# A change to a kernel

A Trainium2 kernel in raw Bass. Each change is traced through the code before it is run; then its result is given, and at the end why.

## The inputs

From the reference program:

~~~python
kernel_name = 'mk_gnn_ffn_d1_gnn_r64_172ed7'
~~~

The reference program's inputs, by name, type and shape:

~~~text
x: float32 [128, 768]
src: int32 [4096]
dst: int32 [4096]
L0_gnn_W1: float32 [768, 6144]
L0_gnn_a_src1: float32 [8, 768]
L0_gnn_a_dst1: float32 [8, 768]
L0_gnn_b1: float32 [6144]
L0_gnn_W2: float32 [6144, 768]
L0_gnn_a_src2: float32 [1, 768]
L0_gnn_a_dst2: float32 [1, 768]
L0_gnn_b2: float32 [768]
L0_ffn_Wg: float32 [768, 8]
L0_ffn_bg: float32 [8]
L0_ffn_W1: float32 [8, 768, 3072]
L0_ffn_b1: float32 [8, 3072]
L0_ffn_W2: float32 [8, 3072, 768]
L0_ffn_b2: float32 [8, 768]
L0_ffn_Wv: float32 [768]
L0_ffn_bv: float32 []
L0_ffn_Wm: float32 [768]
L0_ffn_bm: float32 []
L0_ffn_Wo: float32 [2, 768]
L0_ffn_bo: float32 [768]
L0_ffn_bk_scale: float32 []
~~~

## The kernel

This version passes the check below. Parts that the changes do not touch are left out, as marked.

~~~python
import concourse.bass as bass
from concourse import mybir
from contextlib import ExitStack
P = 128
N = 128
D = 768
HEADS = 8
EDGES = 4096
EXPERTS = 8
HID = 3072
KT = D // P
HB = D // 2
QU = HID // D
CAP = 64
ROUNDS = EXPERTS
SLOTS = 8
GRAINS = 4
KEEP = 12
EPS = 1e-5
VMAX = 3.0
FCLAMP = 10.0
NEG = -1e30
FAR = 1e18
GROUP = 4
GNN_HALVES = 2 * 2 * HEADS
ROUND_HALVES = 2 * 2 * QU
UNITS = [("up", 0), ("up", 1), ("down", 0), ("up", 2), ("down", 1), ("up", 3), ("down", 2), ("down", 3)]
def gnn_moe_kernel(nc, x, src, dst, gw1, gas1, gad1, gb1, gw2, gas2, gad2, gb2,
                   wg, bg, w1, b1, w2, b2, wv, bv, wm, bm, wo, bo, bks, out):
    f32, f32r, bf16, i32 = mybir.dt.float32, mybir.dt.float32r, mybir.dt.bfloat16, mybir.dt.int32
    ALU, ACT = mybir.AluOpType, mybir.ActivationFunctionType
    AX = mybir.AxisListType.X
    V, S, G, T = nc.vector, nc.scalar, nc.gpsimd, nc.tensor
    ctx = ExitStack()
    with ctx:
        ctx.enter_context(nc.allow_non_contiguous_dma(reason="the gate's columns, 768 words each"))
        def sem(name):
            return ctx.enter_context(nc.semaphore(name))
        base = (nc.sbuf_base + 31) // 32 * 32
        ctx.enter_context(nc.sbuf_tensor("slab", [P, (nc.sbuf_usable_end - base - 64) // 4], f32))
        top = [base]
        def size(shape, dt):
            n = 2 if dt == bf16 else 4
            for s in shape[1:]:
                n *= s
            return (n + 31) // 32 * 32
        def place(name, shape, dt=f32):
            t = nc.alloc_sbuf_tensor_at(name, shape, dt, offset=top[0])
            top[0] += size(shape, dt)
            return t
        def region(tenants):
            first, end, got = top[0], top[0], []
            for tensors in tenants:
                top[0] = first
                got += [place(*t) for t in tensors]
                end = max(end, top[0])
            top[0] = end
            return got
        raw = place("raw", [P, SLOTS, 3, D])
        h_sb, whi, wlo = region([
            [("h_sb", [P, HEADS, D])],
            [("whi", [P, GRAINS, 3, HB], f32r), ("wlo", [P, GRAINS, 3, HB], f32r)]])
        (src_hot, dst_hot, eluT, gathered, upper, biased, active, hidden,
         y_sb, ffn, place_now, place_T) = region([
             [("src_hot", [P, 8, P], bf16), ("dst_hot", [P, 8, P], bf16)],
             [("eluT", [P, HEADS * KT, P])],
             [("gathered", [P, KT, P], f32r), ("upper", [P, 2, D]), ("biased", [P, KT, CAP]),
              ("active", [P, KT, CAP]), ("hidden", [P, 2, KT, P], f32r), ("y_sb", [P, D]),
              ("ffn", [P, D]), ("place_now", [P, P]), ("place_T", [P, P])]])
        rows, cf_d, cf_u, cf_t, v_row, alt, alt_i, g_rows = region([
            [("rows", [1, 2, D])],
            [("cf_d", [1, N, 4]), ("cf_u", [1, N + 1, 4]), ("cf_t", [1, 16]), ("v_row", [1, P]),
             ("alt", [1, 2, P]), ("alt_i", [1, P], i32), ("g_rows", [1, 6, P])]])
        att_rows, wo_rows, wv_rows = region([
            [("att_rows", [P, 2, 2, D])],
            [("wo_rows", [P, 2, D]), ("wv_rows", [P, D])]])
        att2_rows = place("att2_rows", [P, 2, D])
        bias_rows = place("bias_rows", [P, 2, D])
        x_sb = place("x_sb", [P, D])
        x1 = place("x1", [P, D])
        xc = place("xc", [P, D])
        xn = place("xn", [P, D])
# ... lines 83 to 91 left out
        free_i = place("free_i", [P, P], i32)
        part_i = place("part_i", [P, 1], i32)
        free_f = place("free_f", [P, P])
        part_f = place("part_f", [P, 1])
        ident = place("ident", [P, P])
# ... lines 97 to 100 left out
        ones = place("ones", [P, P])
# ... lines 102 to 112 left out
        bk_c = place("bk_c", [P, 1])
# ... lines 114 to 122 left out
        best8 = place("best8", [P, EXPERTS])
        rank = place("rank", [P, EXPERTS + 2])
        over = place("over", [P, EXPERTS])
        route_f = place("route_f", [P, 2])
        route = place("route", [P, 2], i32)
        score_row = place("score_row", [1, 2, P])
        top16 = place("top16", [1, 16])
        keep = place("keep", [P, 1])
        feats = place("feats", [P, 2])
        assert top[0] <= nc.sbuf_usable_end, (top[0], nc.sbuf_usable_end)
        ps = ctx.enter_context(nc.psum_tensor("ps", [P, 8, 512], f32))
        def col(i, n=1):
            return small[:, i:i + n]
        SUM, MEAN, VAR, RSTD, MX, SS, RS = 0, 1, 2, 3, 4, 12, 20
        TOPP, NEGZ, SCORE, THR, VCOL, SMAX, IDX = 28, 29, 30, 31, 32, 33, 34
        raw_in = [sem(f"raw_in{i}") for i in range(SLOTS)]
        used = sem("used")
        x_in, edges_in, small_in = sem("x_in"), sem("edges_in"), sem("small_in")
        row_in = sem("row_in")
        spread = sem("spread")
        iota_done, pool_ones = sem("iota_done"), sem("pool_ones")
        dve_step = sem("dve_step")
# ... lines 145 to 159 left out
                                                          sem("thr_ready"), sem("thr_done"))
        hi_ready, lo_ready, lo_pool = sem("hi_ready"), sem("lo_ready"), sem("lo_pool")
        upper_ready = sem("upper_ready")
        turned, biased_ready, gelu_done, hidden_ready = (sem("turned"), sem("biased_ready"),
                                                         sem("gelu_done"), sem("hidden_ready"))
        y_ready, scattered, ffn_added = sem("y_ready"), sem("scattered"), sem("ffn_added")
        place_ready, place_turned, place_T_ready = (sem("place_ready"), sem("place_turned"),
                                                    sem("place_T_ready"))
        gather_done, gathered_ready = sem("gather_done"), sem("gathered_ready")
        v_ready, v_turned, g_ready, g_turned = sem("v_ready"), sem("v_turned"), sem("g_ready"), sem("g_turned")
        cf_step = sem("cf_step")
        final_ready, out_done = sem("final_ready"), sem("out_done")
        def used_in(r, pos):
            return GRAINS * (2 * HEADS + 2 * QU * r + pos)
        def blocks(t):
            return t.rearrange("p (b c) -> p b c", b=2)
        block = ctx.enter_context(nc.Block())
        @block.sync
        def _(sp):
            def gnn_half(n):
                unit, half = n // 2, n % 2
                if unit < HEADS:
                    rows_ = gw1[half * 3 * P:(half + 1) * 3 * P, unit * D:(unit + 1) * D]
                else:
                    at = (unit - HEADS) * D + half * 3 * P
                    rows_ = gw2[at:at + 3 * P, :]
                return rows_.rearrange("(k p) c -> p k c", p=P)
# ... lines 187 to 213 left out
        def _(pool):
# ... lines 215 to 217 left out
            def fetch(i):
                for j in range(2):
                    pool.dma_start(rows[0:1, j, :], pairs[i][j]).then_inc(row_in, 16)
            G.iota(free_i[:, :], pattern=[[1, P]], base=0, channel_multiplier=0).then_inc(iota_done, 1)
            G.iota(part_i[:, :], pattern=[[0, 1]], base=0, channel_multiplier=1).then_inc(iota_done, 1)
            G.memset(half_pow[:, :], -0.5).then_inc(pool_ones, 1)
            fetch(0)
            pool.wait_ge(var_ready, 1)
            pool.wait_ge(pool_ones, 1)
            G.tensor_tensor(col(RSTD), col(VAR), half_pow[:, :], ALU.pow).then_inc(rstd_ready, 1)
            for i in range(len(pairs)):
                pool.wait_ge(row_in, 32 * (i + 1))
                if 2 <= i < HEADS:
                    pool.wait_ge(alpha_used, i - 1)
                if i < HEADS:
                    target = att_rows[:, i % 2, :, :]
                    n = 2
                else:
                    target = targets[i - HEADS]
                    if target is wo_rows:
                        pool.wait_ge(alpha_used, HEADS)
                    n = 1 if i == len(pairs) - 1 else 2
                    target = target[:, :].unsqueeze(1) if n == 1 else target[:, :, :]
                G.partition_broadcast(target.rearrange("p a c -> p (a c)"),
                                      rows[0:1, 0:n, :].rearrange("p a c -> p (a c)")).then_inc(spread, 1)
                if i + 1 < len(pairs):
                    pool.wait_ge(spread, i + 1)
                    fetch(i + 1)
            pool.wait_ge(var_ready, 2)
            G.tensor_tensor(col(RSTD), col(VAR), half_pow[:, :], ALU.pow).then_inc(rstd_ready, 1)
            def round_(r):
                for pos in range(2 * QU):
                    slot = (2 * pos + 1) % SLOTS
                    pool.wait_ge(hi_ready, GRAINS * (2 * QU * r + pos) + 4)
                    G.tensor_tensor(wlo[:, 3, :, :], raw[:, slot, :, HB:D], whi[:, 3, :, :].bitcast(f32),
                                    ALU.subtract).then_inc(lo_pool, 1)
            pool.wait_ge(route_ready, 1)
            rounds = pool.value_load(route[0:1, 0:1], min_val=ROUNDS, max_val=ROUNDS + 1)
            with pool.Fori(0, rounds) as r:
                round_(r)
        @block.scalar
        def _(act):
# ... lines 260 to 278 left out
            def take_head(h):
                act.wait_ge(used, GRAINS * (h + 1))
                b = 2 * (h % 2)
                S.copy(blocks(h_sb[:, h, :]), ps[:, b:b + 2, 0:HB]).then_inc(h_ready, 1)
            def exponents(a, n):
                act.wait_ge(att_shift, a + 1)
                S.activation(att_p[:, 0:n, :], att_e[:, 0:n, :], ACT.Exp).then_inc(att_exp, 1)
            def elu_exponent(k):
                act.wait_ge(elu_in, k + 1)
                S.activation(elu_e[:, k % 2, :, :], elu_e[:, k % 2, :, :], ACT.Exp).then_inc(elu_exp, 1)
# ... lines 289 to 299 left out
            for k in range(8, 16):
                elu_exponent(k)
            act.wait_ge(used, GRAINS * 2 * HEADS)
            S.copy(blocks(h2_sb[:, :]), ps[:, 0:2, 0:HB]).then_inc(h2_ready, 1)
            exponents(2, 1)
            act.wait_ge(gate_in, 1)
            S.activation(prob[:, :], prob[:, :], ACT.Exp)
            S.activation(col(SCORE), logit[:, EXPERTS:EXPERTS + 1], ACT.Exp, scale=-1.0).then_inc(gate_exp, 1)
            act.wait_ge(rank_done, 1)
            act.wait_ge(place_ready, 1)
            S.copy(hot_T[:, :], ps[0:EXPERTS, 7, 128:256]).then_inc(hot_T_ready, 1)
            def round_(r):
                def split_high(pos, grains):
                    for j in grains:
                        half, b = j // 2, j % 2
                        slot = (2 * pos + half) % SLOTS
                        if b == 0:
                            act.wait_ge(raw_in[slot], 16 * (GNN_HALVES // SLOTS + 2 * r + (2 * pos + half) // SLOTS + 1))
                        act.wait_ge(used, used_in(r, pos - 1) + j + 1)
                        S.copy(whi[:, j, :, :], raw[:, slot, :, b * HB:(b + 1) * HB]).then_inc(hi_ready, 1)
                def take_upper(q):
                    act.wait_ge(used, used_in(r, UNITS.index(("up", q)) + 1))
                    b = 2 * (q % 2)
                    S.copy(blocks(upper[:, q % 2, :]), ps[:, b:b + 2, 0:HB]).then_inc(upper_ready, 1)
                def gelu(q):
                    act.wait_ge(biased_ready, QU * r + q + 1)
                    S.activation(active[:, :, :], biased[:, :, :], ACT.Gelu_apprx_tanh).then_inc(gelu_done, 1)
                for pos, (kind, q) in enumerate(UNITS):
                    if kind == "up":
                        split_high(pos, range(GRAINS))
                        if q == 0:
                            act.wait_ge(place_turned, r + 1)
                            S.copy(place_T[:, :], ps[:, 5, HB:512]).then_inc(place_T_ready, 1)
                        if 1 <= q:
                            take_upper(q - 1)
                    else:
                        split_high(pos, range(2))
                        gelu(q)
                        split_high(pos, range(2, GRAINS))
                        if q == QU - 2:
                            take_upper(QU - 1)
                act.wait_ge(used, used_in(r, 2 * QU))
                S.copy(blocks(y_sb[:, :]), ps[:, 6:8, 0:HB]).then_inc(y_ready, 1)
            act.wait_ge(route_ready, 1)
            rounds = act.value_load(route[0:1, 0:1], min_val=ROUNDS, max_val=ROUNDS + 1)
            with act.Fori(0, rounds) as r:
                round_(r)
        @block.vector
        def _(dve):
            steps = [0]
            def step(ins):
                steps[0] += 1
                ins.then_inc(dve_step, 1)
                dve.wait_ge(dve_step, steps[0])
# ... lines 354 to 363 left out
            step(V.tensor_scalar(ident[:, :], free_f[:, :], part_f[:, :], None, ALU.is_equal))
            V.tensor_tensor(fold[:, :], ident[:, 0:CAP], ident[:, CAP:2 * CAP], ALU.add).then_inc(consts, 1)
            def normalise(source, i):
                step(V.tensor_scalar(col(MEAN), col(SUM), 1.0 / D, None, ALU.mult))
                step(V.tensor_scalar(xc[:, :], source[:, :], col(MEAN), None, ALU.subtract))
                step(V.tensor_tensor_reduce(out=xn[:, :], in0=xc[:, :], in1=xc[:, :], scale=1.0, scalar=0.0,
                                            op0=ALU.mult, op1=ALU.add, accum_out=col(SS)))
                V.tensor_scalar(col(VAR), col(SS), 1.0 / D, EPS, ALU.mult, ALU.add).then_inc(var_ready, 1)
                dve.wait_ge(rstd_ready, i)
                V.tensor_scalar(xn[:, :], xc[:, :], col(RSTD), None, ALU.mult).then_inc(xn_ready, 1)
            def take_xT(i):
                dve.wait_ge(xT_done, i)
                V.tensor_copy(xT[:, :, :].rearrange("p (b k) t -> p b (k t)", b=2),
                              ps[:, 5:7, 0:HB]).then_inc(xT_ready, 1)
# ... lines 378 to 394 left out
            def head_alpha(h):
                dve.wait_ge(h_ready, h + 1)
                dve.wait_ge(spread, h + 1)
                for j in range(2):
                    dot = V.tensor_tensor_reduce(out=xc[:, :], in0=h_sb[:, h, :], in1=att_rows[:, h % 2, j, :],
                                                 scale=1.0, scalar=0.0, op0=ALU.mult, op1=ALU.add,
                                                 accum_out=alpha[:, j, h:h + 1])
                    if j == 0:
                        step(dot)
                dot.then_inc(alpha_used, 1)
                dve.wait_ge(alpha_used, h + 1)
            def attention(a, n, dst_alpha, turned_at):
                R = ps[:, 4, 0:n * P].rearrange("p (h s) -> p h s", h=n)
# ... lines 408 to 413 left out
                step(V.reduce_max(col(MX, n), e, AX))
                V.tensor_tensor(e, e, col(MX, n).unsqueeze(2).to_broadcast(shape), ALU.subtract).then_inc(att_shift, 1)
                dve.wait_ge(att_exp, a + 1)
                step(V.tensor_tensor(p, p, counts[:, :].unsqueeze(1).to_broadcast(shape), ALU.mult))
                step(V.reduce_sum(col(SS, n), p, AX))
                step(V.reciprocal(col(RS, n), col(SS, n)))
                V.tensor_tensor(p, p, col(RS, n).unsqueeze(2).to_broadcast(shape), ALU.mult).then_inc(att_prob, 1)
                dve.wait_ge(att_turned, a + 1)
                V.tensor_copy(att_T[:, 0:n, :].rearrange("p h s -> p (h s)"), turned_at).then_inc(att_ready, 1)
            def elu(k):
# ... lines 424 to 428 left out
                step(V.tensor_tensor(y, ps[:, 5 + k % 2, 0:HB].rearrange("p (j t) -> p j t", j=3),
                                     gb1_T[:, 3 * k:3 * k + 3].unsqueeze(2).to_broadcast(shape), ALU.add))
                V.tensor_scalar(e, y, 0.0, None, ALU.min).then_inc(elu_in, 1)
                step(V.tensor_scalar(y, y, 0.0, None, ALU.max))
                if k % 8:
                    elu_out(k - 1)
            def elu_out(k):
                dve.wait_ge(elu_exp, k + 1)
                V.scalar_tensor_tensor(out=eluT[:, 3 * k:3 * k + 3, :], in0=elu_e[:, k % 2, :, :], scalar=-1.0,
                                       in1=elu_y[:, k % 2, :, :], op0=ALU.add, op1=ALU.add).then_inc(elu_ready, 1)
            for h in range(4):
                head_alpha(h)
            head_alpha(4)
            attention(0, GROUP, alpha[:, 1, 0:GROUP], ps[:, 4, 0:512])
            head_alpha(5)
            head_alpha(6)
            dve.wait_ge(bias_ready, 1)
            for k in range(4):
                elu(k)
            head_alpha(7)
            for k in range(4, 8):
                elu(k)
            elu_out(7)
            dve.wait_ge(spread, HEADS + 2)
            V.tensor_tensor(x1[:, :], x_sb[:, :], bias_rows[:, 0, :], ALU.add)
            attention(1, GROUP, alpha[:, 1, GROUP:2 * GROUP], ps[:, 4, 0:512])
# ... lines 455 to 457 left out
            dve.wait_ge(h2_ready, 1)
            dve.wait_ge(spread, HEADS + 1)
            for j in range(2):
                dot = V.tensor_tensor_reduce(out=xc[:, :], in0=h2_sb[:, :],
# ... lines 462 to 465 left out
            dot.then_inc(alpha_used, 1)
            dve.wait_ge(alpha_used, HEADS + 1)
            attention(2, 1, alpha2[:, 1, :], ps[:, 4, P:2 * P])
            dve.wait_ge(out2_done, 1)
# ... lines 470 to 475 left out
            step(V.reduce_max(col(SMAX), logit[:, 0:EXPERTS], AX))
            V.tensor_scalar(prob[:, :], logit[:, 0:EXPERTS], col(SMAX), None, ALU.subtract).then_inc(gate_in, 1)
            dve.wait_ge(gate_exp, 1)
            step(V.reduce_sum(col(SS), prob[:, :], AX))
# ... lines 480 to 484 left out
            step(V.tensor_reduce(col(IDX), best8[:, :], AX, ALU.min))
            V.tensor_scalar(hot[:, :], e8[:, :], col(IDX), None, ALU.is_equal).then_inc(onehot_ready, 1)
            dve.wait_ge(rank_done, 1)
            V.tensor_scalar(over[:, :], ps[:, 7, 24:32], float(CAP), None, ALU.is_gt)
# ... lines 489 to 491 left out
            V.tensor_scalar(place_now[:, :], slot_no[:, :, :].rearrange("p a j -> p (a j)"), rank[:, 0:1],
                            None, ALU.is_equal).then_inc(place_ready, 1)
            V.reduce_sum(route_f[:, 0:1], over[:, :], AX)
            step(V.tensor_tensor_reduce(out=best8[:, :], in0=over[:, :], in1=free_f[:, 0:EXPERTS], scale=1.0,
# ... lines 496 to 502 left out
            def take_gathered(r_done, bank):
                dve.wait_ge(gather_done, r_done)
                view = ps[:, bank, 0:HB].rearrange("p (k j) -> p k j", k=KT)
                V.tensor_copy(gathered[:, :, 0:CAP], view).then_inc(gathered_ready, 1)
                dve.wait_ge(gathered_ready, 2 * r_done - 1)
                V.tensor_tensor(gathered[:, :, CAP:P], view, gathered[:, :, 0:CAP].bitcast(f32),
                                ALU.subtract).then_inc(gathered_ready, 1)
            take_gathered(1, 6)
            step(V.tensor_tensor(b1_over[:, :, :], b1_T[:, 0:EXPERTS, :],
                                 over[:, :].unsqueeze(2).to_broadcast([P, EXPERTS, QU * KT]), ALU.mult))
            step(V.reduce_sum(b1_T[:, EXPERTS, :], b1_over[:, :, :].rearrange("p e j -> p j e"), AX))
            step(V.tensor_scalar(col(SCORE), col(SCORE), 1.0, None, ALU.add))
            V.reciprocal(col(SCORE), col(SCORE)).then_inc(score_ready, 1)
            dve.wait_ge(score_turned, 1)
            step(V.tensor_copy(score_row[:, 0, :], ps[0:1, 7, 256:384]))
            step(V.max(top16[:, 0:8], score_row[:, 0, :]))
            step(V.match_replace(out=score_row[:, 1, :], in_to_replace=top16[:, 0:8],
                                 in_values=score_row[:, 0, :], imm_value=-1.0))
            V.max(top16[:, 8:16], score_row[:, 1, :]).then_inc(thr_ready, 1)
            dve.wait_ge(thr_done, 1)
            V.tensor_scalar(keep[:, :], col(SCORE), ps[:, 7, 32:33], None, ALU.is_ge)
            dve.wait_ge(small_in, 16 * 10)
            V.scalar_tensor_tensor(out=x1[:, :], in0=bias_rows[:, 1, :], scalar=bk_c[:, :], in1=x1[:, :],
                                   op0=ALU.mult, op1=ALU.add)
            def add_ffn(n):
                dve.wait_ge(scattered, n)
                dve.wait_ge(ffn_added, n)
                V.tensor_tensor(blocks(ffn[:, :]), ps[:, 4:6, 0:HB], blocks(ffn[:, :]),
                                ALU.add).then_inc(ffn_added, 1)
            def round_(r):
                unit0 = 2 * QU * r
                def split_low(pos, grains):
                    for j in grains:
                        half, b = j // 2, j % 2
                        slot = (2 * pos + half) % SLOTS
                        dve.wait_ge(hi_ready, GRAINS * (unit0 + pos) + j + 1)
                        V.tensor_tensor(wlo[:, j, :, :], raw[:, slot, :, b * HB:(b + 1) * HB],
                                        whi[:, j, :, :].bitcast(f32), ALU.subtract).then_inc(lo_ready, 1)
                def add_bias(q):
                    dve.wait_ge(turned, QU * r + q + 1)
                    V.tensor_tensor(biased[:, :, :], ps[:, 4, 0:HB].rearrange("p (k j) -> p k j", k=KT),
                                    b1_T[:, bass.ds(r, 1), q * KT:(q + 1) * KT].rearrange("p o k -> p (o k)")
                                    .unsqueeze(2).to_broadcast([P, KT, CAP]),
                                    ALU.add).then_inc(biased_ready, 1)
                def split_hidden(q):
                    dve.wait_ge(gelu_done, QU * r + q + 1)
                    V.tensor_copy(hidden[:, q % 2, :, 0:CAP], active[:, :, :]).then_inc(hidden_ready, 1)
                    dve.wait_ge(hidden_ready, 2 * (QU * r + q) + 1)
                    V.tensor_tensor(hidden[:, q % 2, :, CAP:P], active[:, :, :],
                                    hidden[:, q % 2, :, 0:CAP].bitcast(f32), ALU.subtract).then_inc(hidden_ready, 1)
                for pos, (kind, q) in enumerate(UNITS):
                    if kind == "up":
                        split_low(pos, range(3))
                        if q == 0:
                            add_ffn(r + 1)
                            dve.wait_ge(place_turned, r + 1)
                            V.tensor_scalar(place_now[:, :], slot_no[:, :, :].rearrange("p a j -> p (a j)"),
                                            rank[:, bass.ds(r + 1, 1)], None, ALU.is_equal).then_inc(place_ready, 1)
                    else:
                        split_low(pos, range(1))
                        add_bias(q)
                        split_low(pos, range(1, 2))
                        split_hidden(q)
                        split_low(pos, range(2, 3))
                        if q == QU - 2:
                            take_gathered(r + 2, 5)
            dve.wait_ge(route_ready, 1)
            rounds = dve.value_load(route[0:1, 0:1], min_val=ROUNDS, max_val=ROUNDS + 1)
            with dve.Fori(0, rounds) as r:
                round_(r)
            dve.wait_ge(scattered, rounds + 1)
            dve.wait_ge(ffn_added, rounds + 1)
            step(V.tensor_tensor(blocks(ffn[:, :]), ps[:, 4:6, 0:HB], blocks(ffn[:, :]), ALU.add))
            dve.wait_ge(spread, HEADS + 4)
            step(V.tensor_scalar(ffn[:, :], ffn[:, :], col(TOPP), None, ALU.mult))
            step(V.tensor_tensor_reduce(out=xc[:, :], in0=ffn[:, :], in1=wv_rows[:, :], scale=1.0, scalar=0.0,
                                        op0=ALU.mult, op1=ALU.add, accum_out=col(VCOL)))
            step(V.tensor_tensor(col(VCOL), col(VCOL), bv_c[:, :], ALU.add))
            V.tensor_scalar(col(VCOL), col(VCOL), VMAX, -VMAX, ALU.min, ALU.max).then_inc(v_ready, 1)
            V.tensor_tensor(x1[:, :], x1[:, :], ffn[:, :], ALU.add)
            V.tensor_scalar(alt_i[:, :], free_i[0:1, :], 1, None, ALU.bitwise_and)
            V.memset(cf_d[:, :, :], 1.0)
            step(V.memset(cf_u[:, 0, :], 0.0))
            V.memset(cf_u[:, 0, 0:1], FAR)
            step(V.memset(cf_u[:, 0, 2:3], FAR))
            step(V.tensor_copy(alt[:, 0, :], alt_i[:, :]))
            step(V.tensor_scalar(alt[:, 1, :], alt[:, 0, :], -2.0, 1.0, ALU.mult, ALU.add))
            dve.wait_ge(v_turned, 1)
            step(V.tensor_copy(v_row[:, :], ps[0:1, 7, 0:P]))
            V.tensor_tensor(cf_d[:, :, 0], v_row[:, :], alt[:, 1, :], ALU.mult)
            step(V.tensor_tensor(cf_d[:, :, 2], v_row[:, ::-1], alt[:, 1, :], ALU.mult))
            CF_UNROLL, CF_OPS = 4, 5
            with dve.Fori(0, N // CF_UNROLL) as i:
                for k in range(CF_UNROLL):
                    at = i * CF_UNROLL + k
                    u = cf_u[:, bass.ds(at, 1), :].rearrange("p o (d c) -> p (o d) c", d=2)
                    nxt = cf_u[:, bass.ds(at + 1, 1), :].rearrange("p o (d c) -> p (o d) c", d=2)
                    dd = cf_d[:, bass.ds(at, 1), :].rearrange("p o (d c) -> p (o d) c", d=2)
                    sq = cf_t[:, 0:4].rearrange("p (d c) -> p d c", d=2)
                    ops = [
                        lambda: V.tensor_tensor(sq, u, u, ALU.mult),
                        lambda: V.tensor_tensor(cf_t[:, 4:6], sq[:, :, 0], sq[:, :, 1], ALU.add),
                        lambda: V.reciprocal(cf_t[:, 6:8], cf_t[:, 4:6]),
                        lambda: V.tensor_tensor(cf_t[:, 8:12].rearrange("p (d c) -> p d c", d=2), u,
                                                cf_t[:, 6:8].unsqueeze(2).to_broadcast([1, 2, 2]), ALU.mult),
                        lambda: V.tensor_tensor(nxt, cf_t[:, 8:12].rearrange("p (d c) -> p d c", d=2), dd, ALU.add),
                    ]
                    for o, op in enumerate(ops):
                        op().then_inc(cf_step, 1)
                        dve.wait_ge(cf_step, i * (CF_UNROLL * CF_OPS) + k * CF_OPS + o + 1)
            g = [g_rows[:, n, :] for n in range(6)]
            step(V.tensor_tensor(g[0], cf_u[:, 1:N + 1, 0], cf_d[:, :, 0], ALU.subtract))
            step(V.tensor_tensor(g[0], g[0], alt[:, 1, :], ALU.mult))
            step(V.tensor_tensor(g[1], cf_u[:, N:0:-1, 2], alt[:, 1, ::-1], ALU.mult))
            step(V.tensor_tensor(g[0], g[0], g[1], ALU.add))
            step(V.tensor_tensor(g[1], cf_u[:, 1:N + 1, 1], cf_u[:, N:0:-1, 3], ALU.add))
            step(V.tensor_scalar(g[1], g[1], -1.0, None, ALU.add))
            V.tensor_tensor(g[2], g[0], g[0], ALU.mult)
            step(V.tensor_tensor(g[3], g[1], g[1], ALU.mult))
            step(V.tensor_tensor(g[2], g[2], g[3], ALU.add))
            step(V.reciprocal(g[3], g[2]))
            V.tensor_tensor(g[4], g[0], g[3], ALU.mult)
            V.tensor_tensor(g[5], g[1], g[3], ALU.mult).then_inc(g_ready, 1)
            dve.wait_ge(g_turned, 1)
            step(V.tensor_scalar(feats[:, :], ps[:, 7, 40:42], keep[:, :], FCLAMP, ALU.mult, ALU.min))
            step(V.tensor_scalar(feats[:, :], feats[:, :], -FCLAMP, bk_c[:, :], ALU.max, ALU.mult))
            step(V.scalar_tensor_tensor(out=x1[:, :], in0=wo_rows[:, 0, :], scalar=feats[:, 0:1], in1=x1[:, :],
                                        op0=ALU.mult, op1=ALU.add))
            V.scalar_tensor_tensor(out=xc[:, :], in0=wo_rows[:, 1, :], scalar=feats[:, 1:2], in1=x1[:, :],
                                   op0=ALU.mult, op1=ALU.add).then_inc(final_ready, 1)
        @block.tensor
        def _(pe):
            def turn_x(i):
                pe.wait_ge(xn_ready, i)
                for k in range(KT):
                    last = T.transpose(ps[:, 5 + k // 3, (k % 3) * P:(k % 3 + 1) * P], xn[:, k * P:(k + 1) * P],
                                       ident[:, :])
                last.then_inc(xT_done, 1)
            pe.wait_ge(consts, 1)
# ... lines 642 to 656 left out
            def raw_ready(n):
                pe.wait_ge(raw_in[n % SLOTS], 16 * (n // SLOTS + 1))
# ... lines 659 to 670 left out
            def scores(a, n, source):
                if a:
                    pe.wait_ge(att_ready, a)
                for h in range(n):
                    last = T.matmul(ps[:, 4, h * P:(h + 1) * P], source(h).to_broadcast([P, P]), ident[:, :],
                                    start=True, stop=True)
                last.then_inc(att_scores, 1)
            def turn_weights(a, n, first):
                pe.wait_ge(att_prob, a + 1)
                for h in range(n):
                    last = T.transpose(ps[:, 4, first + h * P:first + (h + 1) * P], att_p[:, h, :], ident[:, :])
                last.then_inc(att_turned, 1)
# ... lines 683 to 715 left out
            for k in range(4, 8):
                aggregate(k)
            pe.wait_ge(h_ready, HEADS - 1)
            head_down(0)
            pe.wait_ge(alpha_used, HEADS)
            scores(1, GROUP, lambda h: alpha[:, 0, GROUP + h:GROUP + h + 1])
            head_down(1)
# ... lines 723 to 729 left out
            for h in range(4, HEADS):
                head_down(h)
            pe.wait_ge(alpha_used, HEADS + 1)
            scores(2, 1, lambda h: alpha2[:, 0, :])
            turn_weights(2, 1, P)
# ... lines 735 to 748 left out
            T.matmul(ps[:, 7, 24:32], ones[:, :], hot[:, :], start=True, stop=True)
            T.transpose(ps[0:EXPERTS, 7, 128:256], hot[:, :], ident[:, :]).then_inc(rank_done, 1)
            def gather(bank):
                for k in range(KT):
                    last = T.matmul(ps[:, bank, k * CAP:(k + 1) * CAP], xn[:, k * P:(k + 1) * P],
                                    place_now[:, 0:CAP], start=True, stop=True)
                last.then_inc(gather_done, 1)
# ... lines 756 to 762 left out
            pe.wait_ge(score_ready, 1)
            T.matmul(ps[0:1, 7, 256:384], col(SCORE), ident[:, :], start=True, stop=True).then_inc(score_turned, 1)
            pe.wait_ge(thr_ready, 1)
            T.matmul(ps[:, 7, 32:33], ones[0:1, :], top16[0:1, KEEP - 1:KEEP], start=True,
                     stop=True).then_inc(thr_done, 1)
            def round_(r):
                unit0 = 2 * QU * r
                def stream(pos, stationary, bank, first, last_):
                    for j in range(GRAINS):
                        half, b = j // 2, j % 2
                        if j < 3:
                            pe.wait_ge(lo_ready, 3 * (unit0 + pos) + j + 1)
                        else:
                            pe.wait_ge(lo_pool, unit0 + pos + 1)
                        for k in range(3):
                            for part in (whi, wlo):
                                last = T.matmul(ps[:, bank + b, 0:HB], stationary[:, 3 * half + k, :],
                                                part[:, j, k, :],
                                                start=(first and half == 0 and k == 0 and part is whi),
                                                stop=(last_ and half == 1 and k == 2 and part is wlo))
                        last.then_inc(used, 1)
                for pos, (kind, q) in enumerate(UNITS):
                    if kind == "up":
                        if q == 0:
                            pe.wait_ge(gathered_ready, 2 * r + 2)
                        stream(pos, gathered, 2 * (q % 2), True, True)
                        if q == 0:
                            pe.wait_ge(ffn_added, r + 2)
                            T.transpose(ps[:, 5, HB:512], place_now[:, :], ident[:, :]).then_inc(place_turned, 1)
                        if q == QU - 1:
                            pe.wait_ge(place_ready, r + 2)
                            pe.wait_ge(place_T_ready, r + 1)
                            gather(5)
                    else:
                        pe.wait_ge(upper_ready, QU * r + q + 1)
                        for k in range(KT):
                            last = T.matmul(ps[:, 4, k * CAP:(k + 1) * CAP], upper[:, q % 2, k * P:(k + 1) * P],
                                            fold[:, :], start=True, stop=True)
                        last.then_inc(turned, 1)
                        pe.wait_ge(hidden_ready, 2 * (QU * r + q + 1))
                        stream(pos, hidden[:, q % 2, :, :], 6, q == 0, q == QU - 1)
                pe.wait_ge(y_ready, r + 1)
                pe.wait_ge(gathered_ready, 2 * r + 4)
                for b in range(2):
                    last = T.matmul(ps[:, 4 + b, 0:HB], place_T[:, :], y_sb[:, b * HB:(b + 1) * HB],
                                    start=True, stop=True)
                last.then_inc(scattered, 1)
            pe.wait_ge(route_ready, 1)
            rounds = pe.value_load(route[0:1, 0:1], min_val=ROUNDS, max_val=ROUNDS + 1)
            with pe.Fori(0, rounds) as r:
                round_(r)
            pe.wait_ge(v_ready, 1)
            T.matmul(ps[0:1, 7, 0:P], col(VCOL), ident[:, :], start=True, stop=True).then_inc(v_turned, 1)
            pe.wait_ge(g_ready, 1)
            for n in range(2):
                last = T.matmul(ps[:, 7, 40 + n:41 + n], g_rows[0:1, 4 + n, :], ones[0:1, 0:1],
                                start=True, stop=True)
            last.then_inc(g_turned, 1)
_SHAPES = {
    "x": (N, D), "src": (EDGES,), "dst": (EDGES,), "L0_gnn_W1": (D, HEADS * D), "L0_gnn_a_src1": (HEADS, D),
    "L0_gnn_a_dst1": (HEADS, D), "L0_gnn_b1": (HEADS * D,), "L0_gnn_W2": (HEADS * D, D),
    "L0_gnn_a_src2": (1, D), "L0_gnn_a_dst2": (1, D), "L0_gnn_b2": (1, D), "L0_ffn_Wg": (D, EXPERTS),
    "L0_ffn_bg": (1, EXPERTS), "L0_ffn_W1": (EXPERTS, D, HID), "L0_ffn_b1": (EXPERTS, HID),
    "L0_ffn_W2": (EXPERTS, HID, D), "L0_ffn_b2": (EXPERTS, D), "L0_ffn_Wv": (1, D), "L0_ffn_bv": (1, 1),
    "L0_ffn_Wm": (D, 1), "L0_ffn_bm": (1, 1), "L0_ffn_Wo": (2, D), "L0_ffn_bo": (1, D),
    "L0_ffn_bk_scale": (1, 1),
}
def kernel(**inputs):
# ... lines 831 to 836 left out
    for name, shape in _SHAPES.items():
        a = _np.ascontiguousarray(inputs[name]).reshape(shape)
        arrays[f"in_{name}"] = a
        args.append(nc.dram_tensor(f"in_{name}", shape, _mybir.dt.from_np(a.dtype), kind="ExternalInput").ap())
    out = nc.dram_tensor("out", (N, D), _mybir.dt.float32, kind="ExternalOutput").ap()
# ... lines 842 to 845 left out
~~~

## The check

Each version is built for the chip and then run in the instruction-level simulator with its race detector on. The run must end, and the outputs must be finite and agree with the reference within bounds. A version can fail by a data race, a semaphore race, a deadlock, NaN or inf, wrong values, a read of memory that it has not written, or a refusal by the build. The simulator fills memory that was never written with NaN and refuses most reads of bytes that still belong to an earlier tile.

## Change 1, to the kernel above

~~~diff
--- before.py
+++ after.py
@@ -21,6 +21,11 @@
 FCLAMP = 10.0
 NEG = -1e30
 FAR = 1e18
+CL = 8
+CH = N // CL
+BACK = 32
+CP = BACK + CH
+CHUNK_SCALE = 2.3 ** -CL
 GROUP = 4
 GNN_HALVES = 2 * 2 * HEADS
 ROUND_HALVES = 2 * 2 * QU
@@ -67,10 +72,15 @@
              [("gathered", [P, KT, P], f32r), ("upper", [P, 2, D]), ("biased", [P, KT, CAP]),
               ("active", [P, KT, CAP]), ("hidden", [P, 2, KT, P], f32r), ("y_sb", [P, D]),
               ("ffn", [P, D]), ("place_now", [P, P]), ("place_T", [P, P])]])
-        rows, cf_d, cf_u, cf_t, v_row, alt, alt_i, g_rows = region([
-            [("rows", [1, 2, D])],
-            [("cf_d", [1, N, 4]), ("cf_u", [1, N + 1, 4]), ("cf_t", [1, 16]), ("v_row", [1, P]),
-             ("alt", [1, 2, P]), ("alt_i", [1, P], i32), ("g_rows", [1, 6, P])]])
+        (rows, cf_w, cf_v, cf_t, cf_m, cf_mm, cf_s, cf_x, cf_n, cf_p, cf_b, cf_y, cf_th, cf_q, cf_r, cf_a,
+         cf_d, cf_c, cf_g, cf_e, cf_f) = region([
+             [("rows", [1, 2, D])],
+             [("cf_w", [CP, CL + 2, 4 * (CL + 2)]), ("cf_v", [CP, CL]), ("cf_t", [CP, 4 * (CL + 2)]),
+              ("cf_m", [CP, CH, 16]), ("cf_mm", [2, CH, 16]), ("cf_s", [2, CH, 4]), ("cf_x", [2, 4, 4]),
+              ("cf_n", [2, CH]), ("cf_p", [CP, CH, 4]), ("cf_b", [CP, 4]), ("cf_y", [CP, CL + 1, 2, 4]),
+              ("cf_th", [CP, CL + 1, 2]), ("cf_q", [CP, 3, CL, 2]), ("cf_r", [CP, CL]), ("cf_a", [CP, CL, 2]),
+              ("cf_d", [CH, CL, 2]), ("cf_c", [CH, CL, 2]), ("cf_g", [CH, CL, 2]), ("cf_e", [CH, CL]),
+              ("cf_f", [P, CL, 2])]])
         att_rows, wo_rows, wv_rows = region([
             [("att_rows", [P, 2, 2, D])],
             [("wo_rows", [P, 2, D]), ("wv_rows", [P, D])]])
@@ -129,6 +139,20 @@
         top16 = place("top16", [1, 16])
         keep = place("keep", [P, 1])
         feats = place("feats", [P, 2])
+        shifted_i = place("shifted_i", [P, 4], i32)
+        shifted = place("shifted", [P, 4])
+        wide_i = place("wide_i", [P, 2, P], i32)
+        wide = place("wide", [P, 2, P])
+        to_forward = place("to_forward", [P, CP])
+        to_back = place("to_back", [P, CP])
+        step_mask = place("step_mask", [P, CL])
+        own_step = place("own_step", [P, CL])
+        v_steps = place("v_steps", [P, CL])
+        own_chunk = place("own_chunk", [CP, CH])
+        direction = place("direction", [CP, 2])
+        to_chunks = place("to_chunks", [2, CP])
+        turn_back = place("turn_back", [CP, CH])
+        to_nodes = place("to_nodes", [CH, P])
         assert top[0] <= nc.sbuf_usable_end, (top[0], nc.sbuf_usable_end)
         ps = ctx.enter_context(nc.psum_tensor("ps", [P, 8, 512], f32))
         def col(i, n=1):
@@ -166,8 +190,8 @@
         place_ready, place_turned, place_T_ready = (sem("place_ready"), sem("place_turned"),
                                                     sem("place_T_ready"))
         gather_done, gathered_ready = sem("gather_done"), sem("gathered_ready")
-        v_ready, v_turned, g_ready, g_turned = sem("v_ready"), sem("v_turned"), sem("g_ready"), sem("g_turned")
-        cf_step = sem("cf_step")
+        v_ready, v_turned = sem("v_ready"), sem("v_turned")
+        cf_init, cf_ready, cf_moved = sem("cf_init"), sem("cf_ready"), sem("cf_moved")
         final_ready, out_done = sem("final_ready"), sem("out_done")
         def used_in(r, pos):
             return GRAINS * (2 * HEADS + 2 * QU * r + pos)
@@ -245,6 +269,17 @@
                     fetch(i + 1)
             pool.wait_ge(var_ready, 2)
             G.tensor_tensor(col(RSTD), col(VAR), half_pow[:, :], ALU.pow).then_inc(rstd_ready, 1)
+            pool.wait_ge(spread, len(pairs))
+            G.memset(cf_w[:, 0:2, :], 0.0).then_inc(cf_init, 1)
+            G.memset(cf_s[:, 0, :], 0.0).then_inc(cf_init, 1)
+            G.memset(cf_d[:, :, 1], -1.0)
+            pool.wait_ge(cf_init, 2)
+            for at in range(2):
+                for row, sign in ((0, 1.0), (1, 1.0), (2, -1.0), (3, -1.0)):
+                    first = 4 * row + 2 * at + row % 2
+                    G.memset(cf_w[:, at, first::16], sign)
+            G.memset(cf_s[:, 0, 0:1], 1.0 / FAR)
+            G.memset(cf_s[:, 0, 2:3], 1.0).then_inc(cf_init, 1)
             def round_(r):
                 for pos in range(2 * QU):
                     slot = (2 * pos + 1) % SLOTS
@@ -340,6 +375,7 @@
                             take_upper(QU - 1)
                 act.wait_ge(used, used_in(r, 2 * QU))
                 S.copy(blocks(y_sb[:, :]), ps[:, 6:8, 0:HB]).then_inc(y_ready, 1)
+            S.preload_act_table(ACT.Gelu_apprx_tanh)
             act.wait_ge(route_ready, 1)
             rounds = act.value_load(route[0:1, 0:1], min_val=ROUNDS, max_val=ROUNDS + 1)
             with act.Fori(0, rounds) as r:
@@ -436,6 +472,27 @@
                 dve.wait_ge(elu_exp, k + 1)
                 V.scalar_tensor_tensor(out=eluT[:, 3 * k:3 * k + 3, :], in0=elu_e[:, k % 2, :, :], scalar=-1.0,
                                        in1=elu_y[:, k % 2, :, :], op0=ALU.add, op1=ALU.add).then_inc(elu_ready, 1)
+            V.tensor_scalar(shifted_i[:, 0:1], part_i[:, :], 3, None, ALU.logical_shift_right)
+            V.tensor_scalar(shifted_i[:, 1:2], part_i[:, :], CL - 1, None, ALU.bitwise_and)
+            V.tensor_scalar(shifted_i[:, 2:3], part_i[:, :], CH - 1, None, ALU.bitwise_and)
+            V.tensor_scalar(wide_i[:, 0, :], free_i[:, :], 3, None, ALU.logical_shift_right)
+            V.tensor_scalar(wide_i[:, 1, :], free_i[:, :], 5, None, ALU.logical_shift_right)
+            V.memset(to_forward[:, :], 0.0)
+            step(V.memset(to_back[:, :], 0.0))
+            V.tensor_copy(wide[:, :, :], wide_i[:, :, :])
+            step(V.tensor_copy(shifted[:, 0:3], shifted_i[:, 0:3]))
+            step(V.tensor_scalar(shifted[:, 3:4], shifted[:, 0:1], -1.0, float(CH - 1), ALU.mult, ALU.add))
+            V.tensor_scalar(to_forward[:, 0:CH], free_f[:, 0:CH], shifted[:, 0:1], None, ALU.is_equal)
+            V.tensor_scalar(to_back[:, BACK:CP], free_f[:, 0:CH], shifted[:, 3:4], None, ALU.is_equal)
+            V.tensor_scalar(step_mask[:, :], free_f[:, 0:CL], shifted[:, 1:2], None, ALU.is_equal)
+            V.tensor_scalar(own_chunk[:, :], free_f[0:CP, 0:CH], shifted[0:CP, 2:3], CHUNK_SCALE,
+                            ALU.is_equal, ALU.mult)
+            V.tensor_scalar(direction[:, 0:1], part_f[0:CP, :], float(CH), None, ALU.is_lt)
+            V.tensor_scalar(direction[:, 1:2], part_f[0:CP, :], float(BACK), None, ALU.is_ge)
+            V.tensor_scalar(to_chunks[:, :], wide[0:2, 1, 0:CP], part_f[0:2, :], None, ALU.is_equal)
+            V.tensor_scalar(turn_back[:, :], free_f[0:CP, 0:CH], part_f[0:CP, :], None, ALU.add)
+            step(V.tensor_scalar(to_nodes[:, :], wide[0:CH, 0, :], part_f[0:CH, :], None, ALU.is_equal))
+            V.tensor_scalar(turn_back[:, :], turn_back[:, :], float(CP - 1), None, ALU.is_equal)
             for h in range(4):
                 head_alpha(h)
             head_alpha(4)
@@ -520,7 +577,10 @@
                                  in_values=score_row[:, 0, :], imm_value=-1.0))
             V.max(top16[:, 8:16], score_row[:, 1, :]).then_inc(thr_ready, 1)
             dve.wait_ge(thr_done, 1)
-            V.tensor_scalar(keep[:, :], col(SCORE), ps[:, 7, 32:33], None, ALU.is_ge)
+            step(V.tensor_scalar(keep[:, :], col(SCORE), ps[:, 7, 32:33], None, ALU.is_ge))
+            V.tensor_scalar(own_step[:, :], step_mask[:, :], keep[:, :], None, ALU.mult)
+            dve.wait_ge(spread, HEADS + 3)
+            V.tensor_scalar(wo_rows[:, 1, :], wo_rows[:, 1, :], -1.0, None, ALU.mult)
             dve.wait_ge(small_in, 16 * 10)
             V.scalar_tensor_tensor(out=x1[:, :], in0=bias_rows[:, 1, :], scalar=bk_c[:, :], in1=x1[:, :],
                                    op0=ALU.mult, op1=ALU.add)
@@ -578,54 +638,63 @@
             step(V.tensor_tensor_reduce(out=xc[:, :], in0=ffn[:, :], in1=wv_rows[:, :], scale=1.0, scalar=0.0,
                                         op0=ALU.mult, op1=ALU.add, accum_out=col(VCOL)))
             step(V.tensor_tensor(col(VCOL), col(VCOL), bv_c[:, :], ALU.add))
-            V.tensor_scalar(col(VCOL), col(VCOL), VMAX, -VMAX, ALU.min, ALU.max).then_inc(v_ready, 1)
+            step(V.tensor_scalar(col(VCOL), col(VCOL), VMAX, -VMAX, ALU.min, ALU.max))
+            V.tensor_scalar(v_steps[:, :], step_mask[:, :], col(VCOL), None, ALU.mult).then_inc(v_ready, 1)
             V.tensor_tensor(x1[:, :], x1[:, :], ffn[:, :], ALU.add)
-            V.tensor_scalar(alt_i[:, :], free_i[0:1, :], 1, None, ALU.bitwise_and)
-            V.memset(cf_d[:, :, :], 1.0)
-            step(V.memset(cf_u[:, 0, :], 0.0))
-            V.memset(cf_u[:, 0, 0:1], FAR)
-            step(V.memset(cf_u[:, 0, 2:3], FAR))
-            step(V.tensor_copy(alt[:, 0, :], alt_i[:, :]))
-            step(V.tensor_scalar(alt[:, 1, :], alt[:, 0, :], -2.0, 1.0, ALU.mult, ALU.add))
+            dve.wait_ge(cf_init, 3)
             dve.wait_ge(v_turned, 1)
-            step(V.tensor_copy(v_row[:, :], ps[0:1, 7, 0:P]))
-            V.tensor_tensor(cf_d[:, :, 0], v_row[:, :], alt[:, 1, :], ALU.mult)
-            step(V.tensor_tensor(cf_d[:, :, 2], v_row[:, ::-1], alt[:, 1, :], ALU.mult))
-            CF_UNROLL, CF_OPS = 4, 5
-            with dve.Fori(0, N // CF_UNROLL) as i:
-                for k in range(CF_UNROLL):
-                    at = i * CF_UNROLL + k
-                    u = cf_u[:, bass.ds(at, 1), :].rearrange("p o (d c) -> p (o d) c", d=2)
-                    nxt = cf_u[:, bass.ds(at + 1, 1), :].rearrange("p o (d c) -> p (o d) c", d=2)
-                    dd = cf_d[:, bass.ds(at, 1), :].rearrange("p o (d c) -> p (o d) c", d=2)
-                    sq = cf_t[:, 0:4].rearrange("p (d c) -> p d c", d=2)
-                    ops = [
-                        lambda: V.tensor_tensor(sq, u, u, ALU.mult),
-                        lambda: V.tensor_tensor(cf_t[:, 4:6], sq[:, :, 0], sq[:, :, 1], ALU.add),
-                        lambda: V.reciprocal(cf_t[:, 6:8], cf_t[:, 4:6]),
-                        lambda: V.tensor_tensor(cf_t[:, 8:12].rearrange("p (d c) -> p d c", d=2), u,
-                                                cf_t[:, 6:8].unsqueeze(2).to_broadcast([1, 2, 2]), ALU.mult),
-                        lambda: V.tensor_tensor(nxt, cf_t[:, 8:12].rearrange("p (d c) -> p d c", d=2), dd, ALU.add),
-                    ]
-                    for o, op in enumerate(ops):
-                        op().then_inc(cf_step, 1)
-                        dve.wait_ge(cf_step, i * (CF_UNROLL * CF_OPS) + k * CF_OPS + o + 1)
-            g = [g_rows[:, n, :] for n in range(6)]
-            step(V.tensor_tensor(g[0], cf_u[:, 1:N + 1, 0], cf_d[:, :, 0], ALU.subtract))
-            step(V.tensor_tensor(g[0], g[0], alt[:, 1, :], ALU.mult))
-            step(V.tensor_tensor(g[1], cf_u[:, N:0:-1, 2], alt[:, 1, ::-1], ALU.mult))
-            step(V.tensor_tensor(g[0], g[0], g[1], ALU.add))
-            step(V.tensor_tensor(g[1], cf_u[:, 1:N + 1, 1], cf_u[:, N:0:-1, 3], ALU.add))
-            step(V.tensor_scalar(g[1], g[1], -1.0, None, ALU.add))
-            V.tensor_tensor(g[2], g[0], g[0], ALU.mult)
-            step(V.tensor_tensor(g[3], g[1], g[1], ALU.mult))
-            step(V.tensor_tensor(g[2], g[2], g[3], ALU.add))
-            step(V.reciprocal(g[3], g[2]))
-            V.tensor_tensor(g[4], g[0], g[3], ALU.mult)
-            V.tensor_tensor(g[5], g[1], g[3], ALU.mult).then_inc(g_ready, 1)
-            dve.wait_ge(g_turned, 1)
-            step(V.tensor_scalar(feats[:, :], ps[:, 7, 40:42], keep[:, :], FCLAMP, ALU.mult, ALU.min))
-            step(V.tensor_scalar(feats[:, :], feats[:, :], -FCLAMP, bk_c[:, :], ALU.max, ALU.mult))
+            step(V.tensor_copy(cf_v[:, :], ps[0:CP, 7, 0:CL]))
+            V.tensor_copy(cf_d[:, :, 0], cf_v[0:CH, :])
+            for i in range(CL):
+                n = 4 * (CL + 1 - i)
+                step(V.tensor_tensor(cf_t[:, 0:n], cf_w[:, i + 1, 4:4 + n], cf_w[:, i, 0:n], ALU.subtract))
+                step(V.scalar_tensor_tensor(out=cf_w[:, i + 2, 0:n], in0=cf_w[:, i + 1, 0:n],
+                                            scalar=cf_v[:, i:i + 1], in1=cf_t[:, 0:n], op0=ALU.mult, op1=ALU.add))
+            V.tensor_tensor(cf_m[:, :, :].rearrange("p c (a b) -> p c a b", a=2),
+                            cf_w[:, CL:CL + 2, 0:8].unsqueeze(1).to_broadcast([CP, CH, 2, 8]),
+                            own_chunk[:, :].unsqueeze(2).unsqueeze(3).to_broadcast([CP, CH, 2, 8]),
+                            ALU.mult).then_inc(cf_ready, 1)
+            dve.wait_ge(cf_moved, 1)
+            step(V.tensor_copy(cf_mm[:, :, :], ps[0:2, 7, 0:16 * CH].rearrange("p (c m) -> p c m", c=CH)))
+            for c in range(CH - 1):
+                step(V.tensor_tensor(cf_x[:, :, :], cf_mm[:, c, :].rearrange("p (a b) -> p a b", a=4),
+                                     cf_s[:, c, :].unsqueeze(1).to_broadcast([2, 4, 4]), ALU.mult))
+                step(V.reduce_sum(cf_s[:, c + 1, :], cf_x[:, :, :], AX))
+            step(V.tensor_reduce(cf_n[:, :], cf_s[:, :, :], AX, ALU.max, apply_absolute_value=True))
+            step(V.reciprocal(cf_n[:, :], cf_n[:, :]))
+            V.tensor_tensor(cf_s[:, :, :], cf_s[:, :, :], cf_n[:, :].unsqueeze(2).to_broadcast([2, CH, 4]),
+                            ALU.mult).then_inc(cf_ready, 1)
+            dve.wait_ge(cf_moved, 2)
+            step(V.tensor_tensor(cf_p[:, :, :], ps[0:CP, 7, 0:4 * CH].rearrange("p (c m) -> p c m", c=CH),
+                                 own_chunk[:, :].unsqueeze(2).to_broadcast([CP, CH, 4]), ALU.mult))
+            step(V.reduce_sum(cf_b[:, :], cf_p[:, :, :].rearrange("p c m -> p m c"), AX))
+            step(V.tensor_tensor(cf_y[:, :, :, :], cf_w[:, 1:CL + 2, 0:8].rearrange("p s (a b) -> p s a b", a=2),
+                                 cf_b[:, :].unsqueeze(1).unsqueeze(1).to_broadcast([CP, CL + 1, 2, 4]), ALU.mult))
+            step(V.reduce_sum(cf_th[:, :, :], cf_y[:, :, :, :], AX))
+            tx, ty = cf_th[:, 1:CL + 1, :], cf_th[:, 0:CL, :]
+            V.tensor_tensor(cf_q[:, 0, :, :], ty, ty, ALU.mult)
+            V.tensor_tensor(cf_q[:, 1, :, :], tx, ty, ALU.mult)
+            step(V.tensor_tensor(cf_q[:, 2, :, :], tx[:, :, ::-1], ty, ALU.mult))
+            V.reduce_sum(cf_r[:, :], cf_q[:, 0, :, :], AX)
+            V.reduce_sum(cf_a[:, :, 0], cf_q[:, 1, :, :], AX)
+            step(V.tensor_tensor(cf_a[:, :, 1], cf_q[:, 2, :, 0], cf_q[:, 2, :, 1], ALU.subtract))
+            step(V.reciprocal(cf_r[:, :], cf_r[:, :]))
+            V.tensor_tensor(cf_a[:, :, :], cf_a[:, :, :], cf_r[:, :].unsqueeze(2).to_broadcast([CP, CL, 2]),
+                            ALU.mult).then_inc(cf_ready, 1)
+            dve.wait_ge(cf_moved, 3)
+            step(V.tensor_tensor(cf_c[:, :, :], ps[0:CH, 7, 0:2 * CL].rearrange("p (j c) -> p j c", j=CL),
+                                 cf_d[:, :, :], ALU.subtract))
+            step(V.tensor_tensor(cf_g[:, :, :], cf_c[:, :, :], cf_c[:, :, :], ALU.mult))
+            step(V.reduce_sum(cf_e[:, :], cf_g[:, :, :], AX))
+            step(V.reciprocal(cf_e[:, :], cf_e[:, :]))
+            V.tensor_tensor(cf_g[:, :, :], cf_c[:, :, :], cf_e[:, :].unsqueeze(2).to_broadcast([CH, CL, 2]),
+                            ALU.mult).then_inc(cf_ready, 1)
+            dve.wait_ge(cf_moved, 4)
+            step(V.tensor_tensor(cf_f[:, :, :], ps[:, 7, 0:2 * CL].rearrange("p (j c) -> p j c", j=CL),
+                                 own_step[:, :].unsqueeze(2).to_broadcast([P, CL, 2]), ALU.mult))
+            step(V.reduce_sum(feats[:, :], cf_f[:, :, :].rearrange("p j c -> p c j"), AX))
+            step(V.tensor_scalar(feats[:, :], feats[:, :], FCLAMP, -FCLAMP, ALU.min, ALU.max))
+            step(V.tensor_scalar(feats[:, :], feats[:, :], bk_c[:, :], None, ALU.mult))
             step(V.scalar_tensor_tensor(out=x1[:, :], in0=wo_rows[:, 0, :], scalar=feats[:, 0:1], in1=x1[:, :],
                                         op0=ALU.mult, op1=ALU.add))
             V.scalar_tensor_tensor(out=xc[:, :], in0=wo_rows[:, 1, :], scalar=feats[:, 1:2], in1=x1[:, :],
@@ -812,12 +881,22 @@
             with pe.Fori(0, rounds) as r:
                 round_(r)
             pe.wait_ge(v_ready, 1)
-            T.matmul(ps[0:1, 7, 0:P], col(VCOL), ident[:, :], start=True, stop=True).then_inc(v_turned, 1)
-            pe.wait_ge(g_ready, 1)
-            for n in range(2):
-                last = T.matmul(ps[:, 7, 40 + n:41 + n], g_rows[0:1, 4 + n, :], ones[0:1, 0:1],
-                                start=True, stop=True)
-            last.then_inc(g_turned, 1)
+            T.matmul(ps[0:CP, 7, 0:CL], to_forward[:, :], v_steps[:, :], start=True, stop=False)
+            T.matmul(ps[0:CP, 7, 0:CL], to_back[:, :], v_steps[:, ::-1], start=False, stop=True).then_inc(v_turned, 1)
+            pe.wait_ge(cf_ready, 1)
+            T.matmul(ps[0:2, 7, 0:16 * CH], direction[:, :], cf_m[:, :, :].rearrange("p c m -> p (c m)"),
+                     start=True, stop=True).then_inc(cf_moved, 1)
+            pe.wait_ge(cf_ready, 2)
+            T.matmul(ps[0:CP, 7, 0:4 * CH], to_chunks[:, :], cf_s[:, :, :].rearrange("p c m -> p (c m)"),
+                     start=True, stop=True).then_inc(cf_moved, 1)
+            pe.wait_ge(cf_ready, 3)
+            T.matmul(ps[0:CH, 7, 0:2 * CL], ident[0:CP, 0:CH], cf_a[:, :, :].rearrange("p j c -> p (j c)"),
+                     start=True, stop=False)
+            T.matmul(ps[0:CH, 7, 0:2 * CL].rearrange("p (j c) -> p j c", j=CL), turn_back[:, :],
+                     cf_a[:, ::-1, :], start=False, stop=True).then_inc(cf_moved, 1)
+            pe.wait_ge(cf_ready, 4)
+            T.matmul(ps[:, 7, 0:2 * CL], to_nodes[:, :], cf_g[:, :, :].rearrange("p j c -> p (j c)"),
+                     start=True, stop=True).then_inc(cf_moved, 1)
 _SHAPES = {
     "x": (N, D), "src": (EDGES,), "dst": (EDGES,), "L0_gnn_W1": (D, HEADS * D), "L0_gnn_a_src1": (HEADS, D),
     "L0_gnn_a_dst1": (HEADS, D), "L0_gnn_b1": (HEADS * D,), "L0_gnn_W2": (HEADS * D, D),
~~~

### Trace

1. The diff in order:
   - New constants are CL=8, CH=16, BACK=32, CP=48 and CHUNK_SCALE=2.3^-8.
   - The `rows` region gets 20 new tenants, and 14 small tensors are placed at the end.
   - Semaphores `g_ready`, `g_turned` and `cf_step` give way to `cf_init`, `cf_ready` and `cf_moved`.
   - Pool gets memsets of `cf_w`, `cf_s` and `cf_d` after `spread`.
   - Act gets `preload_act_table`.
   - DVE builds masks early, makes `keep` a step, builds `own_step` and negates `wo_rows[:,1,:]`.
   - DVE's 128-step recurrence becomes a chunked one.
   - PE gets six matmuls in bank 7.

2. Space. The new tenants add up to 1600+32+160+1024+1024+256+64+64+256+32+288+96+192+32+64+64+64+64+32+64 = 5472 bytes, so `rows` (6144) now sets the region. The old second tenant took 2048+2080+64+512+1024+512+3072 = 9312. The saving is 3168. The new placements take 32+32+1024+1024+192+192+32+32+32+64+32+192+64+512 = 3456. Growth is 288 bytes. The total cannot be formed because the placements of lines 83 to 122 are partly left out. The printed large tensors reach 182368 of about 212992 bytes.

3. Does Pool overwrite `rows` too early? `pool.wait_ge(spread, len(pairs))` follows the last broadcast, and all row DMAs were waited on through `row_in`. Nothing else printed touches `rows`. The two full memsets raise `cf_init` to 2. Pool waits for 2, writes the signs, and the last memset gives 3. DVE waits for 3 before any `cf_*` access. The `cf_d` memset has no increment. Each Q7 core runs its instructions in turn, and the Trainium skill says an instruction completes only when all eight cores are done with their writes landed, so the last memset covers the earlier ones. The sign memsets rewrite the same partitions, on the same cores, after a wait.

4. Initial values. For `at`=0, `first` is 0, 5, 8, 13; for `at`=1 it is 2, 7, 10, 15. Row r holds coefficients of Re((-i)^r T): Re, Im, -Re, -Im, repeating every 16 words. 40 columns hold 10 rows. `cf_s[:,0]` is (1e-18, 0, 1, 0), so the ratio starts at 1e18, as FAR did.

5. Does the loop over i read unwritten columns? At i=0, n=36: it reads `cf_w[:,1,4:40]` and `cf_w[:,0,0:36]`, both memset. At i=3, n=24: it reads `cf_w[:,4,4:28]`, and row 4 was written for 28 at i=2. At i=7, n=8: it reads row 8 columns 4:12, written for 12 at i=6, and writes row 9. Each operation is a step. The reads fit exactly.

6. Meaning. The update is T' = vT - iT - Tprev, so the ratio is v - i - 1/u. The old recurrence with alternating signs is this one up to sign and conjugation. The imaginary part of the result flips sign, and `wo_rows[:,1,:]` times -1 compensates. `cf_d` is (v,-1), which fits forward + backward - diagonal.

7. Masks. `shifted` holds p>>3, p&7, p&15 and 15-(p>>3). `to_forward` sends chunk k to partition k. `to_back` sends it to 32+15-k with `v_steps[:, ::-1]`. Node 0 goes to forward partition 0 step 0 and back partition 47 step 7; node 127 goes to 15/7 and 32/0. `turn_back` is true where f+p=47, so partition 47 returns to chunk 0, with `cf_a[:, ::-1, :]` undoing the step order. `to_nodes` tests f>>3 == p. These agree.

8. Same-engine hazards in the masks. `shifted_i` and `wide_i` precede the stepped memset of `to_back`; the copies precede another step; column 3 is stepped before its readers. `turn_back` is added before the stepped `to_nodes`, then compared. DVE is strict FIFO, and a later completion stands for earlier ones on it. PE reads the masks only after `v_ready` or `cf_ready`, many steps later.

9. Do idle partitions 16..31 give NaN? `to_forward` and `to_back` are zero in those columns, so v=0 is written to PSUM there, not left unwritten. Their `cf_w` is finite, and `direction` gives 0 in both columns. `to_chunks` gives direction 0 for partitions 0..31, so they receive forward states. With v=0 the ratio stays at imaginary part at most -1, so `cf_r` is nonzero and its reciprocal finite. `ident[0:CP,0:CH]` and `turn_back` then multiply finite values by 0.

10. Chunk states. `cf_m` holds 2×8 = 16 words per chunk, as a 4×4 matrix, selected by `own_chunk`. The PE output is 256 words of bank 7. For c=0 the loop writes `cf_s[:,1]`, for c=7 `cf_s[:,8]`, and for c=14 `cf_s[:,15]`; all 16 are written. Per-step growth lies near 1.6 to 3.3 against scale 2.3; over 120 steps that is roughly 1e-18 to 1e19, which is finite. Normalising by the absolute maximum leaves the ratio unchanged, and the scale in `cf_b` also cancels.

11. Cancellation? The incoming ratio lies in the lower half plane and the chunk map's zero in the upper, so the sum does not cancel. The denominator `ty` is not small beside its terms.

12. PSUM bank 7. The first pair of matmuls covers partitions 0..47, with `start=True` then `start=False` on the same area. DVE's copy is a step before `cf_ready`=1, and PE overwrites only after that. The read of `cf_mm` precedes 2, the read of `cf_p` precedes 3, and the read of `cf_c` precedes 4. The third stage again accumulates one identical area. No reader and writer overlap. The last `y_sb` read of bank 7 by Act precedes PE's `y_ready` wait in the final round.

13. Counts. `cf_ready` gets four increments from DVE and `cf_moved` four from PE (one per stage), waited 1 to 4 on both sides, each one's signal preceding the other's wait. No cycle appears. No `dve_step` increment lies inside a Fori, so Python counting holds.

14. Wide operands. `cf_m` uses free dims [16,2,8] and `cf_y` [9,2,4]: three free dims each, within the three 3-D patterns the Trainium skill names for this instruction form. At most one input is in PSUM in each new instruction. All partition starts are 0. GpSimd touches SBUF only.

15. `wo_rows`: `spread` HEADS+3 = 11 follows heads 1..8, att2 9 and bias 10, and precedes wv at HEADS+4. The target list is left out, but the other waits fit. `keep` is stepped before `own_step` reads it. Clamping after the mask equals the old order. `preload_act_table` changes no data, and the later Gelu needs that table.

16. Forecast: no fault was found. The riskiest new access is PE's full-CP read of `cf_a` including partitions 16..31, closed by the zero columns of `to_forward` and `to_back` and by `to_chunks` feeding those partitions a real state. What remains open is the unseen space total and builder acceptance of the new calls. A pass is expected.

Verdict before the run: it passes the check (chance of passing: 84 in 100).

### Result

The version passed the check.

## Why change 1 passed

A near version failed with a data race:

~~~text
PsumBankConflict: PSUM bank conflict (core 0): PE WRITE(ps) and the earlier PE WRITE(ps) both use PSUM bank 7, partitions 0-31, and nothing orders them: the earlier instruction is PE instruction #2132 and engine PE is only synchronized with PE instructions through #2131. PSUM collision: two Tensor Engine matmuls from different row tiles (stationary operands at SBUF partitions 0 and 32, tiling mode 32x32) write the same PSUM bank quadrant (partitions 0-15 and 0-15) without ordering. The PE array runs different row tiles of one tiling mode concurrently; on trn2 this is NRT error 1004 (PSUM_COLLISION) at 4 or more fp32 columns per matmul and silently wrong sums at 1-2 columns.
[cut]
~~~

From that version to this one:

~~~diff
--- before.py
+++ after.py
@@ -491,7 +491,7 @@
             V.tensor_scalar(direction[:, 1:2], part_f[0:CP, :], float(BACK), None, ALU.is_ge)
             V.tensor_scalar(to_chunks[:, :], wide[0:2, 1, 0:CP], part_f[0:2, :], None, ALU.is_equal)
-            V.tensor_scalar(turn_back[BACK:CP, :], free_f[BACK:CP, 0:CH], part_f[BACK:CP, :], None, ALU.add)
+            V.tensor_scalar(turn_back[:, :], free_f[0:CP, 0:CH], part_f[0:CP, :], None, ALU.add)
             step(V.tensor_scalar(to_nodes[:, :], wide[0:CH, 0, :], part_f[0:CH, :], None, ALU.is_equal))
-            V.tensor_scalar(turn_back[BACK:CP, :], turn_back[BACK:CP, :], float(CP - 1), None, ALU.is_equal)
+            V.tensor_scalar(turn_back[:, :], turn_back[:, :], float(CP - 1), None, ALU.is_equal)
             for h in range(4):
                 head_alpha(h)
@@ -891,8 +891,8 @@
                      start=True, stop=True).then_inc(cf_moved, 1)
             pe.wait_ge(cf_ready, 3)
-            T.matmul(ps[0:CH, 7, 0:2 * CL], ident[0:CH, 0:CH], cf_a[0:CH, :, :].rearrange("p j c -> p (j c)"),
+            T.matmul(ps[0:CH, 7, 0:2 * CL], ident[0:CP, 0:CH], cf_a[:, :, :].rearrange("p j c -> p (j c)"),
                      start=True, stop=False)
-            T.matmul(ps[0:CH, 7, 0:2 * CL].rearrange("p (j c) -> p j c", j=CL), turn_back[BACK:CP, :],
-                     cf_a[BACK:CP, ::-1, :], start=False, stop=True).then_inc(cf_moved, 1)
+            T.matmul(ps[0:CH, 7, 0:2 * CL].rearrange("p (j c) -> p j c", j=CL), turn_back[:, :],
+                     cf_a[:, ::-1, :], start=False, stop=True).then_inc(cf_moved, 1)
             pe.wait_ge(cf_ready, 4)
             T.matmul(ps[:, 7, 0:2 * CL], to_nodes[:, :], cf_g[:, :, :].rearrange("p j c -> p (j c)"),
~~~

The weakest place is stage three, where two matmuls accumulate into `ps[0:CH, 7, 0:2 * CL]` with no wait between them.

The near version used `ident[0:CH, 0:CH]`, starting at SBUF partition 0, and `turn_back[BACK:CP, :]`, starting at 32. Each contracted 16 partitions, so they were different row tiles in 32x32 mode writing the same partitions 0-15 of bank 7. The message does not quote source lines, but its start partitions and output size match only this pair. The rule comes from the message and the skill page on PSUM: different row tiles may not write one bank quadrant at the same time.

Here both stationary operands span `0:CP`, 48 partitions from 0, so neither matmul sits in a separate row tile and they run in issue order.

The wider contraction must add only zeros. In `ident[0:CP, 0:CH]`, rows 16 to 47 are zero. In `turn_back[:, :]`, f+p=47 needs p of at least 32 (15+31=46), and rows 0 to 31 are now written. `cf_a` in partitions 16 to 31 must also be finite. Those partitions get v=0 and forward states through `to_chunks`, so `cf_r` is nonzero.

A chip run is not run.

The trace in hindsight. The forecast was right, but its reasons covered only half of the risk. Steps 7 and 9 decided the values: the masks and finite data in idle partitions, which the full-height operands need.

Step 12 said "accumulates one identical area" and "No reader and writer overlap". It never asked whether two writers lie in different row tiles, the hazard in the near version.

Step 1 is false: "PE gets six matmuls in bank 7". The diff adds 2+1+1+2+1 = 7.

The byte sums 5472, 9312 and 3456 recount correctly. Step 2's 182368 for the printed large tensors still counts the old 9312-byte region; after the change the same sum is 179200. Step 2 left the total open and step 16 left builder acceptance open; the pass settles both. Step 15 leaned on the left-out target list, and step 10's growth range was an estimate.

To carry over. When a change adds back-to-back matmuls into one PSUM bank quadrant, compare the start partitions and heights of their stationary operands for different row tiles. If operands are widened to share a tile, check that every added row is written, finite and multiplied by zero.
